# A change to a kernel

A Trainium2 kernel in raw Bass. Each change is traced through the code before it is run; then its result is given, and at the end why.

## The inputs

From the reference program:

~~~python
kernel_name = 'mk_xattn_ffn_d1_seqx_r8_5ac541'
~~~

The reference program's inputs, by name, type and shape:

~~~text
x: float32 [8, 56, 256]
ctx_2048: float32 [8, 1500, 256]
mask_BxSx4224_bf0: bool [8, 56, 528]
L0_xattn_wq: float32 [256, 256]
L0_xattn_wk: float32 [256, 256]
L0_xattn_wv: float32 [256, 256]
L0_xattn_wo: float32 [256, 256]
L0_ffn_router_w: float32 [8, 256]
L0_ffn_gate_w: float32 [8, 512, 256]
L0_ffn_up_w: float32 [8, 512, 256]
L0_ffn_down_w: float32 [8, 256, 512]
~~~

## The kernel

This version passes the check below.

~~~python
from contextlib import ExitStack
import numpy as np
import concourse.bass as bass
from concourse import mybir
F32 = mybir.dt.float32
F32R = mybir.dt.float32r
I32 = mybir.dt.int32
ALU = mybir.AluOpType
ACT = mybir.ActivationFunctionType
AXX = mybir.AxisListType.X
P = 128
B, SQ, D = 8, 56, 256
KV = 1500
E, I = 8, 512
HALF = P // 2
PAIRS = B // 2
KD = D // P
CH = 12
CP = KV // CH
SB = 3
SC = KV // SB
GC = CH // SB
BANK = 512
TOK = B * SQ
PT = 2 * SQ
IC = I // P
UNITS = E * IC
GW = KD * I
WCOLS = 2 * GW + IC * D
PIECES = [slice(0, 704), slice(704, 1376), slice(1376, 2 * GW), slice(2 * GW, WCOLS)]
TSLOTS, NSLOTS = 3, 4
SCALE = 1.0 / 16.0
EPS = 1e-5
TOP_P = 0.9
MASKED = -3.0e38
IDENT_STEPS, CONSTS = 2, 10
def build(nc, x, wproj, rw, ctx_t, ctx_n, wffn, out):
    with ExitStack() as ctx:
        def sb(name, shape, dt=F32):
            return ctx.enter_context(nc.sbuf_tensor(name, shape, dt))
        def pb(name, cols):
            return ctx.enter_context(nc.psum_tensor(name, [P, cols], F32))
        def sem(name):
            return ctx.enter_context(nc.semaphore(name))
        scores = pb("scores", SB * BANK)
        tail = pb("tail", BANK)
        ptb = [pb(f"ptb{i}", BANK) for i in range(2)]
        ob = pb("ob", BANK)
        mb = pb("mb", BANK)
        gate_ps = [scores[:, 0:TOK], scores[:, 2 * BANK:2 * BANK + TOK]]
        up_ps = [scores[:, BANK:BANK + TOK], tail[:, 0:TOK]]
        y_ps = [ptb[0][:, 0:TOK], ptb[1][:, 0:TOK]]
        wb_ps = ob[:, 0:TOK]
        x2T_cols = tail[:, P:3 * P].rearrange("p (k t) -> p k t", k=KD)
        logit_cols = tail[:, 3 * P:3 * P + E]
        ring = [sb(f"ring{i}", [P, WCOLS]) for i in range(TSLOTS)]
        rows = [sb(f"rows{i}", [P, CH * D]) for i in range(NSLOTS)]
        whi = [sb(f"whi{i}", [P, WCOLS], F32R) for i in range(2)]
        wlo = [sb(f"wlo{i}", [P, WCOLS], F32R) for i in range(2)]
        x0 = sb("x0", [P, PAIRS, D])
        x1 = sb("x1", [P, PAIRS, D])
        xn = sb("xn", [P, PAIRS, D])
        xnT = sb("xnT", [P, KD, PAIRS * P])
        qT = sb("qT", [P, KD, PAIRS * P])
        kT = sb("kT", [P, KD, PAIRS * P])
        vn = sb("vn", [P, PAIRS, D])
        wp = sb("wp", [P, 4, KD, D])
        rws = sb("rws", [P, KD, E])
        probs = sb("probs", [P, KV + P])
        probsT = sb("probsT", [P, (CH + 1) * P])
        tails = sb("tails", [P, P])
        on = sb("on", [P, D])
        oT = sb("oT", [P, D])
        x2T = sb("x2T", [P, KD, P])
        x2hi = sb("x2hi", [P, KD, TOK], F32R)
        x2lo = sb("x2lo", [P, KD, TOK], F32R)
        hhi = [sb(f"hhi{i}", [P, TOK], F32R) for i in range(2)]
        hlo = [sb(f"hlo{i}", [P, TOK], F32R) for i in range(2)]
        ident = sb("ident", [P, P])
        mask = sb("mask", [P, P])
        below = sb("below", [P, E, E])
        self32 = x1[0:2 * E, :, :].rearrange("r n d -> r (n d)").rearrange("r (e m) -> r e m", e=E)
        sel = sb("sel", [2 * E, E, P], F32R)
        w16 = sb("w16", [P, PAIRS, 2 * E], F32R)
        w16T = sb("w16T", [2 * E, TOK], F32R)
        stats = sb("stats", [P, PAIRS, 6])
        mv = sb("mv", [P, PAIRS, 2])
        nr = sb("nr", [P, 5, PAIRS])
        mx = sb("mx", [P, 4 * PAIRS])
        nm = sb("nm", [P, PAIRS])
        rs = sb("rs", [P, 4 * PAIRS])
        rsum = sb("rsum", [P, PAIRS])
        rinv = sb("rinv", [P, PAIRS])
        rt = sb("rt", [P, PAIRS, 8])
        pr = sb("pr", [P, PAIRS, E])
        rex = sb("rex", [P, E])
        sil = [rows[0][:, i * BANK:i * BANK + TOK] for i in range(2)]
        sw = [rows[0][:, (2 + i) * BANK:(2 + i) * BANK + TOK] for i in range(2)]
        hid = [rows[0][:, (4 + i) * BANK:(4 + i) * BANK + TOK] for i in range(2)]
        wbs = [rows[1][:, i * BANK:i * BANK + TOK] for i in range(2)]
        fin = rows[1][:, 2 * BANK:2 * BANK + PAIRS * D].rearrange("p (n d) -> p n d", n=PAIRS)
        cmp = sb("cmp", [P, 3, E, E])
        before = sb("before", [P, E, 2, E])
        pn = sb("pn", [P, E])
        rw8 = sb("rw8", [P, E])
        x_in, wp_in, rw_in = sem("x_in"), sem("wp_in"), sem("rw_in")
        ring_in = [sem(f"ring_in{i}") for i in range(TSLOTS)]
        rows_in = [sem(f"rows_in{i}") for i in range(NSLOTS)]
        consts_ready, sel_ready = sem("consts_ready"), sem("sel_ready")
        dve_step = sem("dve_step")
        xn_ready, xnT_ps, xnT_act, xnT_dve = sem("xn_ready"), sem("xnT_ps"), sem("xnT_act"), sem("xnT_dve")
        proj_ps, proj_act, proj_dve = sem("proj_ps"), sem("proj_act"), sem("proj_dve")
        score_ps, tail_ps, negmax_ready, exp_done = sem("score_ps"), sem("tail_ps"), sem("negmax_ready"), sem("exp_done")
        pt_ps, pt_act, pt_dve, pv_ps = sem("pt_ps"), sem("pt_act"), sem("pt_dve"), sem("pv_ps")
        on_ready, oT_ps, oT_ready, wo_ps = sem("on_ready"), sem("oT_ps"), sem("oT_ready"), sem("wo_ps")
        x1_ready, xn2_ready, x2T_ps = sem("x1_ready"), sem("xn2_ready"), sem("x2T_ps")
        x2f_ready, x2hi_ready, x2lo_ready = sem("x2f_ready"), sem("x2hi_ready"), sem("x2lo_ready")
        logit_ps, rmax_ready, rexp_done, w16_ready = sem("logit_ps"), sem("rmax_ready"), sem("rexp_done"), sem("w16_ready")
        w16T_ps, w16T_ready, wb_ps_ready, wb_ready = sem("w16T_ps"), sem("w16T_ready"), sem("wb_ps_ready"), sem("wb_ready")
        gate_ready, up_ready, silu_done = sem("gate_ready"), sem("up_ready"), sem("silu_done")
        sw_done, hid_done, hhi_done, hlo_done = sem("sw_done"), sem("hid_done"), sem("hhi_done"), sem("hlo_done")
        whi_done, wlo0_done, wlo_done, down_done = sem("whi_done"), sem("wlo0_done"), sem("wlo_done"), sem("down_done")
        yT_act, yT_dve, y_ps_ready, fin_ready = sem("yT_act"), sem("yT_dve"), sem("y_ps_ready"), sem("fin_ready")
        out_done = sem("out_done")
        block = ctx.enter_context(nc.Block())
        def score_bank(j):
            return scores[:, j * BANK:j * BANK + SC]
        def ring_arrived(eng, item):
            eng.wait_ge(ring_in[item % TSLOTS], 16 * (item // TSLOTS + 1))
        def rows_arrived(eng, b):
            eng.wait_ge(rows_in[b % NSLOTS], 16 * (b // NSLOTS + 1))
        def halves(ap):
            return ap.rearrange("p k (h s) -> p k h s", h=2)[:, :, :, 0:SQ]
        def wcol(e, j):
            g = [slice(k * I + j * P, k * I + (j + 1) * P) for k in range(KD)]
            u = [slice(GW + k * I + j * P, GW + k * I + (j + 1) * P) for k in range(KD)]
            d = [slice(2 * GW + j * D + m * P, 2 * GW + j * D + (m + 1) * P) for m in range(KD)]
            return g, u, d
        @block.sync
        def _(sp):
            sp.dma_start(x0[:, :, :], x).then_inc(x_in, 16)
            sp.dma_start(wp[:, :, :, :], wproj).then_inc(wp_in, 16)
            sp.dma_start(rws[:, :, :], rw).then_inc(rw_in, 16)
            def load_columns(b):
                if b >= TSLOTS:
                    sp.wait_ge(score_ps, SB * ((b - TSLOTS) // 2 + 1))
                sp.dma_start(ring[b % TSLOTS][:, 0:KD * KV], ctx_t[b]).then_inc(ring_in[b % TSLOTS], 16)
            def load_rows(b):
                if b >= NSLOTS:
                    sp.wait_ge(pv_ps, (b - NSLOTS) // 2 + 1)
                sp.dma_start(rows[b % NSLOTS][:, :], ctx_n[b]).then_inc(rows_in[b % NSLOTS], 16)
            for m in range(PAIRS + 1):
                for b in (2 * m, 2 * m + 1):
                    if m < PAIRS:
                        load_columns(b)
                for b in (2 * m - 2, 2 * m - 1):
                    if m >= 1:
                        load_rows(b)
            for e in range(E):
                item = B + e
                if e < TSLOTS:
                    sp.wait_ge(score_ps, SB * ((item - TSLOTS) // 2 + 1))
                else:
                    sp.wait_ge(whi_done, IC * (e - TSLOTS + 1))
                    if e == TSLOTS:
                        sp.wait_ge(wlo0_done, IC)
                    else:
                        sp.wait_ge(wlo_done, IC * (e - TSLOTS))
                sp.dma_start(ring[item % TSLOTS][:, :], wffn[e]).then_inc(ring_in[item % TSLOTS], 16)
            for n in range(PAIRS):
                sp.wait_ge(fin_ready, n + 1)
                sp.dma_start(out[2 * n], fin[0:SQ, n, :]).then_inc(out_done, 16)
            sp.wait_ge(out_done, 16 * B)
        @block.gpsimd
        def _(pool):
            built = [0]
            def made(ins):
                built[0] += 1
                ins.then_inc(consts_ready, 1)
                pool.wait_ge(consts_ready, built[0])
            made(pool.memset(ident[:, :], 0.0))
            made(pool.affine_select(out=ident[:, :], in_=ident[:, :], compare_op=ALU.not_equal, fill=1.0, base=0,
                                    pattern=[[-1, P]], channel_multiplier=1))
            made(pool.memset(mask[:, :], MASKED))
            made(pool.memset(mask[0:HALF, 0:SQ], 0.0))
            made(pool.memset(mask[HALF:P, HALF:HALF + SQ], 0.0))
            made(pool.memset(below[:, :, :], 0.0))
            made(pool.affine_select(out=below[:, :, :], in_=below[:, :, :], compare_op=ALU.is_ge, fill=1.0, base=0,
                                    pattern=[[-1, E], [1, E]], channel_multiplier=0))
            made(pool.memset(self32, 0.0))
            for part in range(2):
                made(pool.affine_select(out=self32, in_=self32, compare_op=ALU.not_equal, fill=1.0, base=-part * E,
                                        pattern=[[-1, E], [0, P]], channel_multiplier=1))
            assert built[0] == CONSTS
            ring_arrived(pool, B)
            for j in range(IC):
                pool.wait_ge(whi_done, j + 1)
                c = PIECES[j]
                pool.tensor_tensor(wlo[0][:, c], ring[B % TSLOTS][:, c], whi[0][:, c].bitcast(F32),
                                   ALU.subtract).then_inc(wlo0_done, 1)
        @block.scalar
        def _(act):
            def split_hi(e, j):
                if j == 0:
                    ring_arrived(act, B + e)
                if e >= 2:
                    act.wait_ge(*((up_ready, IC * (e - 1)) if j < IC - 1 else (down_done, IC * (e - 1))))
                c = PIECES[j]
                act.copy(whi[e % 2][:, c], ring[(B + e) % TSLOTS][:, c]).then_inc(whi_done, 1)
            act.wait_ge(xnT_ps, 1)
            act.copy(xnT[:, 0, :], ptb[0][:, :]).then_inc(xnT_act, 1)
            for i, (dst, src) in enumerate(((qT[:, 0, :], ob), (kT[:, 0, :], ptb[0]), (vn[:, 0:2, :], ob))):
                act.wait_ge(proj_ps, 2 * i + 1)
                act.activation(dst, src[:, :], ACT.Copy, scale=SCALE if i == 0 else 1.0).then_inc(proj_act, 1)
            for m in range(PAIRS + 3):
                n, o, x, r = m, m - 1, m - 2, m - 3
                if 0 <= r:
                    act.wait_ge(rmax_ready, r + 1)
                    act.activation(pr[:, r, :], logit_cols, ACT.Exp, bias=rt[:, r, 0:1],
                                   accum_out=rt[:, r, 1:2]).then_inc(rexp_done, 1)
                if n < PAIRS:
                    act.wait_ge(negmax_ready, n + 1)
                    if n >= 1:
                        act.wait_ge(pt_ps, 4 * n)
                    for j in range(SB):
                        act.activation(probs[:, j * SC:(j + 1) * SC], score_bank(j), ACT.Exp, bias=nm[:, n:n + 1],
                                       accum_out=rs[:, 4 * n + j:4 * n + j + 1]).then_inc(exp_done, 1)
                    act.activation(probs[:, KV:KV + P], tails[:, :], ACT.Exp, bias=nm[:, n:n + 1],
                                   accum_out=rs[:, 4 * n + 3:4 * n + 4]).then_inc(exp_done, 1)
                if m == PAIRS:
                    for j in range(IC):
                        split_hi(0, j)
                if n < PAIRS:
                    for j in (0, 2):
                        act.wait_ge(pt_ps, 4 * n + j + 1)
                        if n >= 1 and j == 0:
                            act.wait_ge(pv_ps, n)
                        act.copy(probsT[0:CP, j * BANK:(j + 1) * BANK], ptb[0][0:CP, :]).then_inc(pt_act, 1)
                if 0 <= x < PAIRS:
                    act.wait_ge(x2T_ps, x + 1)
                    if x >= 1:
                        act.wait_ge(logit_ps, x)
                    act.copy(x2T[:, :, :], x2T_cols).then_inc(x2f_ready, 1)
                    act.copy(x2hi[:, :, x * PT:(x + 1) * PT].rearrange("p k (h s) -> p k h s", h=2),
                             halves(x2T_cols)).then_inc(x2hi_ready, 1)
                if 0 <= o < PAIRS:
                    act.wait_ge(oT_ps, o + 1)
                    if o >= 1:
                        act.wait_ge(wo_ps, o)
                    act.copy(oT[:, :], mb[:, 0:D]).then_inc(oT_ready, 1)
            act.wait_ge(w16T_ps, 1)
            act.copy(w16T[:, :].rearrange("r (n h s) -> r n h s", n=PAIRS, h=2),
                     halves(mb[0:2 * E, :].rearrange("r (n t) -> r n t", n=PAIRS))).then_inc(w16T_ready, 1)
            act.wait_ge(wb_ps_ready, 1)
            act.copy(wbs[0], wb_ps).then_inc(wb_ready, 1)
            for e in range(E):
                for j in range(IC):
                    u = IC * e + j
                    act.wait_ge(gate_ready, u + 1)
                    if u >= 2:
                        act.wait_ge(sw_done, u - 1)
                    act.activation(sil[u % 2], gate_ps[u % 2], ACT.Silu).then_inc(silu_done, 1)
                    act.wait_ge(hid_done, u + 1)
                    if u >= 2:
                        act.wait_ge(down_done, u - 1)
                    act.copy(hhi[u % 2][:, :], hid[u % 2]).then_inc(hhi_done, 1)
                    if e + 1 < E:
                        split_hi(e + 1, j)
                        if j == 2:
                            act.wait_ge(wb_ps_ready, e + 2)
                            if e >= 1:
                                act.wait_ge(sw_done, IC * e)
                            act.copy(wbs[(e + 1) % 2], wb_ps).then_inc(wb_ready, 1)
            act.wait_ge(down_done, UNITS)
            act.copy(halves(xnT[:, 0, :].rearrange("p (n t) -> p n t", n=PAIRS)),
                     y_ps[0].rearrange("p (n h s) -> p n h s", n=PAIRS, h=2)).then_inc(yT_act, 1)
            for n in range(PAIRS):
                act.wait_ge(fin_ready, n + 1)
                act.dma_start(out[2 * n + 1], fin[HALF:HALF + SQ, n, :]).then_inc(out_done, 16)
            act.wait_ge(out_done, 16 * B)
        @block.vector
        def _(dve):
            steps = [0]
            def link(ins):
                steps[0] += 1
                ins.then_inc(dve_step, 1)
                dve.wait_ge(dve_step, steps[0])
            def layernorm(src, lo, hi, ready):
                for n in range(lo, hi):
                    ins = dve.bn_stats(stats[:, n, :], src[:, n, :])
                link(ins)
                for n in range(lo, hi):
                    ins = dve.bn_aggr(mv[:, n, :], stats[:, n, :])
                link(ins)
                z, s = nr[:, 3, lo:hi], nr[:, 4, lo:hi]
                link(dve.tensor_scalar(nr[:, 0, lo:hi], mv[:, lo:hi, 1], EPS, 64.0, ALU.add, ALU.mult))
                ins = dve.tensor_scalar(z.bitcast(I32), nr[:, 0, lo:hi].bitcast(I32), -0.5,
                                        float(0x5F3759DF - 2 ** 31), ALU.mult, ALU.add)
                dve.tensor_scalar(nr[:, 1, lo:hi], mv[:, lo:hi, 1], EPS, 16.0, ALU.add, ALU.mult)
                link(dve.tensor_scalar(nr[:, 2, lo:hi], mv[:, lo:hi, 1], EPS, 4.0, ALU.add, ALU.mult))
                for i in range(3):
                    v = nr[:, i, lo:hi]
                    if hi - lo == 1:
                        link(dve.scalar_tensor_tensor(s, z, v, z, ALU.mult, ALU.mult))
                    else:
                        link(dve.tensor_tensor(s, z, z, ALU.mult))
                        link(dve.tensor_tensor(s, s, v, ALU.mult))
                    link(dve.scalar_tensor_tensor(z, s, -3.0, z, ALU.add, ALU.mult))
                for n in range(lo, hi):
                    dve.tensor_scalar(xn[:, n, :], src[:, n, :], mv[:, n, 0:1], z[:, n - lo:n - lo + 1],
                                      ALU.subtract, ALU.mult).then_inc(ready, 1)
            dve.wait_ge(x_in, 16)
            layernorm(x0, 0, PAIRS, xn_ready)
            dve.wait_ge(xnT_ps, 2)
            dve.tensor_copy(xnT[:, 1, :], ptb[1][:, :]).then_inc(xnT_dve, 1)
            dve.wait_ge(proj_ps, 2)
            dve.tensor_scalar(qT[:, 1, :], mb[:, :], SCALE, None, ALU.mult).then_inc(proj_dve, 1)
            dve.wait_ge(consts_ready, CONSTS)
            dve.tensor_copy(sel[:, :, :], self32).then_inc(sel_ready, 1)
            def router_max(r):
                dve.wait_ge(logit_ps, r + 1)
                dve.tensor_reduce(rt[:, r, 0:1], logit_cols, AXX, ALU.max, negate=True).then_inc(rmax_ready, 1)
            def router_weights(r):
                dve.wait_ge(rexp_done, r + 1)
                p, total = pr[:, r, :], rt[:, r, 1:2]
                pf = p.rearrange("q (a f) -> q a f", a=1).broadcast_to([P, E, E])
                pe = p.rearrange("q (f a) -> q f a", a=1).broadcast_to([P, E, E])
                dve.tensor_tensor(cmp[:, 0], pf, pe, ALU.is_gt)
                dve.tensor_tensor(cmp[:, 1], pf, pe, ALU.is_equal)
                dve.reciprocal(rt[:, r, 2:3], total)
                dve.tensor_scalar(rt[:, r, 3:4], total, TOP_P, None, ALU.mult)
                link(dve.tensor_tensor(cmp[:, 2], below[:, :, :], pf, ALU.mult))
                dve.tensor_tensor(before[:, :, 0, :], cmp[:, 0], pf, ALU.mult)
                dve.tensor_scalar(pn[:, :], p, rt[:, r, 2:3], None, ALU.mult)
                link(dve.tensor_tensor(before[:, :, 1, :], cmp[:, 1], cmp[:, 2], ALU.mult))
                link(dve.tensor_reduce(rex[:, :], before[:, :, :, :].rearrange("q e a f -> q e (a f)"), AXX, ALU.add))
                link(dve.scalar_tensor_tensor(rw8[:, :], rex[:, :], rt[:, r, 3:4], pn[:, :], ALU.is_le, ALU.mult))
                link(dve.tensor_copy(w16[:, r, 0:E], rw8[:, :]))
                dve.tensor_tensor(w16[:, r, E:2 * E], rw8[:, :], w16[:, r, 0:E].bitcast(F32),
                                  ALU.subtract).then_inc(w16_ready, 1)
            for m in range(PAIRS + 3):
                n, o, x, r = m, m - 1, m - 2, m - 3
                if n < PAIRS:
                    for j in range(SB):
                        dve.wait_ge(score_ps, SB * n + j + 1)
                        dve.tensor_reduce(mx[:, 4 * n + j:4 * n + j + 1], score_bank(j), AXX, ALU.max)
                if 0 <= r:
                    router_max(r)
                if n < PAIRS:
                    if n == 0:
                        dve.wait_ge(proj_ps, 4)
                        dve.tensor_copy(kT[:, 1, :], ptb[1][:, :]).then_inc(proj_dve, 1)
                        dve.wait_ge(proj_ps, 6)
                        dve.tensor_copy(vn[:, 2:4, :], mb[:, :]).then_inc(proj_dve, 1)
                    dve.wait_ge(tail_ps, n + 1)
                    if n >= 1:
                        dve.wait_ge(exp_done, 4 * n)
                    link(dve.tensor_tensor(tails[:, :], tail[:, 0:P], mask[:, :], ALU.add))
                    link(dve.tensor_reduce(mx[:, 4 * n + 3:4 * n + 4], tails[:, :], AXX, ALU.max))
                    dve.tensor_reduce(nm[:, n:n + 1], mx[:, 4 * n:4 * n + 4], AXX, ALU.max,
                                      negate=True).then_inc(negmax_ready, 1)
                if 0 <= x < PAIRS:
                    dve.wait_ge(wo_ps, x + 1)
                    dve.tensor_tensor(x1[:, x, :], x0[:, x, :], mb[:, D:2 * D], ALU.add).then_inc(x1_ready, 1)
                    dve.wait_ge(x1_ready, x + 1)
                    layernorm(x1, x, x + 1, xn2_ready)
                if 0 <= r:
                    router_weights(r)
                if 0 <= o < PAIRS:
                    dve.wait_ge(exp_done, 4 * o + 4)
                    link(dve.tensor_reduce(rsum[:, o:o + 1], rs[:, 4 * o:4 * o + 4], AXX, ALU.add))
                    link(dve.reciprocal(rinv[:, o:o + 1], rsum[:, o:o + 1]))
                    dve.wait_ge(pv_ps, o + 1)
                    if o >= 1:
                        dve.wait_ge(oT_ps, o)
                    dve.tensor_scalar(on[:, :], ob[:, 0:D], rinv[:, o:o + 1], None, ALU.mult).then_inc(on_ready, 1)
                if n < PAIRS:
                    dve.wait_ge(pt_ps, 4 * n + 2)
                    if n >= 1:
                        dve.wait_ge(pv_ps, n)
                    dve.tensor_copy(probsT[0:CP, BANK:2 * BANK], ptb[1][0:CP, :]).then_inc(pt_dve, 1)
                    dve.wait_ge(pt_ps, 4 * n + 4)
                    dve.tensor_copy(probsT[:, CH * P:(CH + 1) * P], ptb[1][:, 0:P]).then_inc(pt_dve, 1)
                if 0 <= x < PAIRS:
                    dve.wait_ge(x2hi_ready, x + 1)
                    dve.tensor_tensor(x2lo[:, :, x * PT:(x + 1) * PT].rearrange("p k (h s) -> p k h s", h=2),
                                      halves(x2T_cols),
                                      x2hi[:, :, x * PT:(x + 1) * PT].bitcast(F32).rearrange("p k (h s) -> p k h s", h=2),
                                      ALU.subtract).then_inc(x2lo_ready, 1)
            for e in range(E):
                for j in range(IC):
                    u = IC * e + j
                    if j == 0:
                        dve.wait_ge(wb_ready, e + 1)
                    dve.wait_ge(silu_done, u + 1)
                    dve.tensor_tensor(sw[u % 2], sil[u % 2], wbs[e % 2], ALU.mult).then_inc(sw_done, 1)
                    dve.wait_ge(sw_done, u + 1)
                    dve.wait_ge(up_ready, u + 1)
                    dve.tensor_tensor(hid[u % 2], sw[u % 2], up_ps[u % 2], ALU.mult).then_inc(hid_done, 1)
                    dve.wait_ge(hhi_done, u + 1)
                    if u >= 2:
                        dve.wait_ge(down_done, u - 1)
                    dve.tensor_tensor(hlo[u % 2][:, :], hid[u % 2], hhi[u % 2][:, :].bitcast(F32),
                                      ALU.subtract).then_inc(hlo_done, 1)
                    if e + 1 < E:
                        dve.wait_ge(whi_done, IC * (e + 1) + j + 1)
                        c = PIECES[j]
                        dve.tensor_tensor(wlo[(e + 1) % 2][:, c], ring[(B + e + 1) % TSLOTS][:, c],
                                          whi[(e + 1) % 2][:, c].bitcast(F32), ALU.subtract).then_inc(wlo_done, 1)
            dve.wait_ge(down_done, UNITS)
            dve.tensor_copy(halves(xnT[:, 1, :].rearrange("p (n t) -> p n t", n=PAIRS)),
                            y_ps[1].rearrange("p (n h s) -> p n h s", n=PAIRS, h=2)).then_inc(yT_dve, 1)
            for n in range(PAIRS):
                src = (scores[:, n * BANK:n * BANK + D] if n < SB else tail[:, 0:D])
                dve.wait_ge(y_ps_ready, n + 1)
                dve.tensor_tensor(fin[:, n, :], x1[:, n, :], src, ALU.add).then_inc(fin_ready, 1)
        @block.tensor
        def _(pe):
            mm = nc.tensor.matmul
            def transpose(dst, src, last=None):
                ins = nc.tensor.transpose(dst, src, ident[0:src.shape[0], 0:src.shape[0]])
                if last is not None:
                    ins.then_inc(last, 1)
            pe.wait_ge(consts_ready, IDENT_STEPS)
            pe.wait_ge(xn_ready, PAIRS)
            for k in range(KD):
                for n in range(PAIRS):
                    transpose(ptb[k][:, n * P:(n + 1) * P], xn[:, n, k * P:(k + 1) * P],
                              xnT_ps if n == PAIRS - 1 else None)
            pe.wait_ge(wp_in, 16)
            pe.wait_ge(xnT_act, 1)
            pe.wait_ge(xnT_dve, 1)
            def project_columns(w, banks):
                for m in range(KD):
                    for k in range(KD):
                        ins = mm(banks[m][:, :], wp[:, w, k, m * P:(m + 1) * P], xnT[:, k, :], start=k == 0,
                                 stop=k == KD - 1)
                    ins.then_inc(proj_ps, 1)
            project_columns(0, (ob, mb))
            def project_keys_values():
                pe.wait_ge(proj_act, 1)
                pe.wait_ge(proj_dve, 1)
                project_columns(1, ptb)
                for n in range(PAIRS):
                    for k in range(KD):
                        ins = mm((ob if n < 2 else mb)[:, (n % 2) * D:(n % 2 + 1) * D], xnT[:, k, n * P:(n + 1) * P],
                                 wp[:, 2, k, :], start=k == 0, stop=k == KD - 1)
                    if n % 2:
                        ins.then_inc(proj_ps, 1)
            def logits(r):
                pe.wait_ge(x2f_ready, r + 1)
                pe.wait_ge(x2lo_ready, r + 1)
                if r == 0:
                    pe.wait_ge(rw_in, 16)
                for k in range(KD):
                    ins = mm(logit_cols, x2T[:, k, :], rws[:, k, :], start=k == 0, stop=k == KD - 1)
                ins.then_inc(logit_ps, 1)
            def split_ready(e, pieces):
                pe.wait_ge(whi_done, IC * e + pieces)
                pe.wait_ge(*((wlo0_done, pieces) if e == 0 else (wlo_done, IC * (e - 1) + pieces)))
            def gate_up(u):
                e, j = u // IC, u % IC
                g, up, _ = wcol(e, j)
                if j == 0:
                    split_ready(e, IC - 1)
                for dst, cols, ready, freed in ((gate_ps, g, gate_ready, silu_done), (up_ps, up, up_ready, hid_done)):
                    if u >= 2:
                        pe.wait_ge(freed, u - 1)
                    n = 0
                    for k in range(KD):
                        for w, xx in ((whi, x2hi), (whi, x2lo), (wlo, x2hi)):
                            ins = mm(dst[u % 2], w[e % 2][:, cols[k]], xx[:, k, :], start=n == 0, stop=n == 3 * KD - 1)
                            n += 1
                    ins.then_inc(ready, 1)
            def down(u):
                e, j = u // IC, u % IC
                _, _, d = wcol(e, j)
                if j == 0:
                    split_ready(e, IC)
                pe.wait_ge(hhi_done, u + 1)
                pe.wait_ge(hlo_done, u + 1)
                for m in range(KD):
                    for i, (w, h) in enumerate(((whi, hhi), (whi, hlo), (wlo, hhi))):
                        ins = mm(y_ps[m], w[e % 2][:, d[m]], h[u % 2][:, :], start=u == 0 and i == 0,
                                 stop=u == UNITS - 1 and i == 2)
                ins.then_inc(down_done, 1)
            def weight_rows(e):
                if e >= 1:
                    pe.wait_ge(wb_ready, e)
                mm(wb_ps, sel[:, e, :], w16T[:, :], start=True, stop=True).then_inc(wb_ps_ready, 1)
            for m in range(PAIRS + 3):
                n, o, x, r = m, m - 1, m - 2, m - 3
                if n < PAIRS:
                    if n == 0:
                        pe.wait_ge(proj_act, 1)
                        pe.wait_ge(proj_dve, 1)
                    else:
                        pe.wait_ge(exp_done, 4 * n - 1)
                    ring_arrived(pe, 2 * n)
                    ring_arrived(pe, 2 * n + 1)
                    for j in range(SB):
                        for k in range(KD):
                            for h in range(2):
                                ins = mm(scores[h * HALF:(h + 1) * HALF, j * BANK:j * BANK + SC],
                                         qT[:, k, n * P + h * HALF:n * P + (h + 1) * HALF],
                                         ring[(2 * n + h) % TSLOTS][:, k * KV + j * SC:k * KV + (j + 1) * SC],
                                         start=k == 0, stop=k == KD - 1, tile_position=(0, h * HALF))
                        ins.then_inc(score_ps, 1)
                if 0 <= r:
                    logits(r)
                if 0 <= x < PAIRS:
                    pe.wait_ge(oT_ready, x + 1)
                    for k in range(KD):
                        ins = mm(mb[:, D:2 * D], oT[:, k * P:(k + 1) * P], wp[:, 3, k, :], start=k == 0, stop=k == KD - 1)
                    ins.then_inc(wo_ps, 1)
                if n < PAIRS:
                    if n == 0:
                        project_keys_values()
                        pe.wait_ge(proj_act, 2)
                        pe.wait_ge(proj_dve, 2)
                    if 0 <= x:
                        pe.wait_ge(x2lo_ready, x)
                    if 0 <= r:
                        pe.wait_ge(rexp_done, r + 1)
                    for k in range(KD):
                        ins = mm(tail[:, 0:P], qT[:, k, n * P:(n + 1) * P], kT[:, k, n * P:(n + 1) * P],
                                 start=k == 0, stop=k == KD - 1)
                    ins.then_inc(tail_ps, 1)
                if 0 <= o < PAIRS:
                    if o == 0:
                        pe.wait_ge(proj_act, 3)
                    else:
                        pe.wait_ge(on_ready, o)
                    for c in range(CH):
                        j = c // GC
                        if c % GC == 0:
                            if j % 2:
                                pe.wait_ge(pt_dve, 2 * o + 1)
                            else:
                                pe.wait_ge(pt_act, 2 * o + j // 2 + 1)
                        if c == 0:
                            rows_arrived(pe, 2 * o)
                            rows_arrived(pe, 2 * o + 1)
                        for h in range(2):
                            mm(ob[h * HALF:(h + 1) * HALF, 0:D], probsT[0:CP, c * P + h * HALF:c * P + (h + 1) * HALF],
                               rows[(2 * o + h) % NSLOTS][0:CP, c * D:(c + 1) * D], start=c == 0, stop=False,
                               tile_position=(0, h * HALF), skip_group_check=True)
                    pe.wait_ge(pt_dve, 2 * o + 2)
                    if o == 0:
                        pe.wait_ge(proj_dve, 3)
                    mm(ob[:, 0:D], probsT[:, CH * P:(CH + 1) * P], vn[:, o, :], start=False, stop=True,
                       skip_group_check=True).then_inc(pv_ps, 1)
                if n < PAIRS:
                    for j in range(SB + 1):
                        g = 4 * n + j
                        pe.wait_ge(exp_done, g + 1)
                        if g >= 2:
                            pe.wait_ge(pt_dve if j % 2 else pt_act, g // 2)
                        if j < SB:
                            for i in range(GC):
                                c = GC * j + i
                                transpose(ptb[j % 2][0:CP, i * P:(i + 1) * P], probs[:, c * CP:(c + 1) * CP],
                                          pt_ps if i == GC - 1 else None)
                        else:
                            transpose(ptb[j % 2][:, 0:P], probs[:, KV:KV + P], pt_ps)
                if 0 <= x < PAIRS:
                    pe.wait_ge(xn2_ready, x + 1)
                    if x >= 1:
                        pe.wait_ge(rexp_done, x)
                    for k in range(KD):
                        transpose(x2T_cols[:, k, :], xn[:, x, k * P:(k + 1) * P], x2T_ps if k == KD - 1 else None)
                if 0 <= o < PAIRS:
                    pe.wait_ge(on_ready, o + 1)
                    if o == 0:
                        pe.wait_ge(proj_dve, 3)
                    else:
                        pe.wait_ge(x1_ready, o)
                    for k in range(KD):
                        transpose(mb[:, k * P:(k + 1) * P], on[:, k * P:(k + 1) * P], oT_ps if k == KD - 1 else None)
            gate_up(0)
            pe.wait_ge(rexp_done, PAIRS)
            gate_up(1)
            pe.wait_ge(w16_ready, PAIRS)
            for n in range(PAIRS):
                transpose(mb[0:2 * E, n * P:(n + 1) * P], w16[:, n, :].bitcast(F32), w16T_ps if n == PAIRS - 1 else None)
            pe.wait_ge(w16T_ready, 1)
            pe.wait_ge(sel_ready, 1)
            weight_rows(0)
            down(0)
            for u in range(2, UNITS):
                gate_up(u)
                down(u - 1)
                if u % IC == 2 and u // IC + 1 < E:
                    weight_rows(u // IC + 1)
            down(UNITS - 1)
            pe.wait_ge(yT_act, 1)
            pe.wait_ge(yT_dve, 1)
            for n in range(PAIRS):
                dst = scores[:, n * BANK:n * BANK + D] if n < SB else tail[:, 0:D]
                for k in range(KD):
                    transpose(dst[:, k * P:(k + 1) * P], xnT[:, k, n * P:(n + 1) * P], y_ps_ready if k == KD - 1 else None)
def kernel(x, ctx_2048, mask_BxSx4224_bf0, L0_xattn_wq, L0_xattn_wk, L0_xattn_wv, L0_xattn_wo,
           L0_ffn_router_w, L0_ffn_gate_w, L0_ffn_up_w, L0_ffn_down_w):
    import concourse.bacc as bacc
    from concourse.bass_utils import run_bass_kernel_spmd
    x = np.asarray(x)
    ctx = np.asarray(ctx_2048)
    xp = np.zeros((2, HALF, PAIRS, D), x.dtype)
    xp[:, :SQ] = x.reshape(PAIRS, 2, SQ, D).transpose(1, 2, 0, 3)
    proj = np.stack([np.asarray(w).T.reshape(KD, P, D).transpose(1, 0, 2)
                     for w in (L0_xattn_wq, L0_xattn_wk, L0_xattn_wv, L0_xattn_wo)], axis=1)
    router = np.asarray(L0_ffn_router_w).T.reshape(KD, P, E).transpose(1, 0, 2)
    ctx_t = ctx.reshape(B, CP, CH, KD, P).transpose(0, 4, 3, 2, 1).reshape(B, P, KD * KV)
    ctx_n = np.zeros((B, P, CH * D), ctx.dtype)
    ctx_n[:, :CP] = ctx.reshape(B, CP, CH * D)
    def width_first(w):
        return np.asarray(w).transpose(0, 2, 1).reshape(E, KD, P, I).transpose(0, 2, 1, 3).reshape(E, P, GW)
    down = np.asarray(L0_ffn_down_w).transpose(0, 2, 1).reshape(E, IC, P, D).transpose(0, 2, 1, 3).reshape(E, P, IC * D)
    wffn = np.concatenate([width_first(L0_ffn_gate_w), width_first(L0_ffn_up_w), down], axis=2)
    arrays = {"xp": xp.reshape(P, PAIRS, D), "wproj": proj, "router": router,
              "ctx_t": ctx_t, "ctx_n": ctx_n, "wffn": wffn}
    arrays = {k: np.ascontiguousarray(v) for k, v in arrays.items()}
    nc = bacc.Bacc("TRN2", target_bir_lowering=False, num_devices=1)
    args = [nc.dram_tensor(k, v.shape, mybir.dt.from_np(v.dtype), kind="ExternalInput").ap() for k, v in arrays.items()]
    args.append(nc.dram_tensor("out", (B, SQ, D), F32, kind="ExternalOutput").ap())
    build(nc, *args)
    result = run_bass_kernel_spmd(nc, [arrays], core_ids=[0])
    return result.results[0]["out"]
~~~

## The check

Each version is built for the chip and then run in the instruction-level simulator with its race detector on. The run must end, and the outputs must be finite and agree with the reference within bounds. A version can fail by a data race, a semaphore race, a deadlock, NaN or inf, wrong values, a read of memory that it has not written, or a refusal by the build. The simulator fills memory that was never written with NaN and refuses most reads of bytes that still belong to an earlier tile.

## Change 1, to the kernel above

~~~diff
--- before.py
+++ after.py
@@ -27,8 +27,10 @@
 UNITS = E * IC
 GW = KD * I
 WCOLS = 2 * GW + IC * D
-PIECES = [slice(0, 704), slice(704, 1376), slice(1376, 2 * GW), slice(2 * GW, WCOLS)]
+PIECES = [slice(j * WCOLS // IC, (j + 1) * WCOLS // IC) for j in range(IC)]
+EARLY = 3
 TSLOTS, NSLOTS = 3, 4
+HT = TOK // 2
 SCALE = 1.0 / 16.0
 EPS = 1e-5
 TOP_P = 0.9
@@ -48,9 +50,9 @@
         ob = pb("ob", BANK)
         mb = pb("mb", BANK)
         gate_ps = [scores[:, 0:TOK], scores[:, 2 * BANK:2 * BANK + TOK]]
-        up_ps = [scores[:, BANK:BANK + TOK], tail[:, 0:TOK]]
+        up_ps = [scores[:, BANK:BANK + TOK], ob[:, 0:TOK]]
         y_ps = [ptb[0][:, 0:TOK], ptb[1][:, 0:TOK]]
-        wb_ps = ob[:, 0:TOK]
+        wb_ps = tail[:, 0:TOK]
         x2T_cols = tail[:, P:3 * P].rearrange("p (k t) -> p k t", k=KD)
         logit_cols = tail[:, 3 * P:3 * P + E]
         ring = [sb(f"ring{i}", [P, WCOLS]) for i in range(TSLOTS)]
@@ -167,10 +169,11 @@
                     else:
                         sp.wait_ge(wlo_done, IC * (e - TSLOTS))
                 sp.dma_start(ring[item % TSLOTS][:, :], wffn[e]).then_inc(ring_in[item % TSLOTS], 16)
-            for n in range(PAIRS):
-                sp.wait_ge(fin_ready, n + 1)
-                sp.dma_start(out[2 * n], fin[0:SQ, n, :]).then_inc(out_done, 16)
-            sp.wait_ge(out_done, 16 * B)
+            out_v = out.rearrange("(n h) s d -> h s n d", h=2)
+            for n in (0, 2):
+                sp.wait_ge(fin_ready, n + 2)
+                sp.dma_start(out_v[0, :, n:n + 2, :], fin[0:SQ, n:n + 2, :]).then_inc(out_done, 16)
+            sp.wait_ge(out_done, 16 * PAIRS)
         @block.gpsimd
         def _(pool):
             built = [0]
@@ -204,14 +207,17 @@
                 if j == 0:
                     ring_arrived(act, B + e)
                 if e >= 2:
-                    act.wait_ge(*((up_ready, IC * (e - 1)) if j < IC - 1 else (down_done, IC * (e - 1))))
+                    act.wait_ge(*((up_ready, IC * (e - 1)) if j < EARLY else (down_done, IC * (e - 1))))
                 c = PIECES[j]
                 act.copy(whi[e % 2][:, c], ring[(B + e) % TSLOTS][:, c]).then_inc(whi_done, 1)
-            act.wait_ge(xnT_ps, 1)
-            act.copy(xnT[:, 0, :], ptb[0][:, :]).then_inc(xnT_act, 1)
-            for i, (dst, src) in enumerate(((qT[:, 0, :], ob), (kT[:, 0, :], ptb[0]), (vn[:, 0:2, :], ob))):
+            for h in range(2):
+                c = slice(h * D, (h + 1) * D)
+                act.wait_ge(xnT_ps, 2 * h + 1)
+                act.copy(xnT[:, 0, c], ptb[0][:, c]).then_inc(xnT_act, 1)
+            for i, (dst, src) in enumerate(((qT[:, 0, :], ob[:, :]), (kT[:, 0, :], scores[:, 0:BANK]))):
                 act.wait_ge(proj_ps, 2 * i + 1)
-                act.activation(dst, src[:, :], ACT.Copy, scale=SCALE if i == 0 else 1.0).then_inc(proj_act, 1)
+                act.activation(dst, src, ACT.Copy,
+                               scale=SCALE if i == 0 else 1.0).then_inc(proj_act, 1)
             for m in range(PAIRS + 3):
                 n, o, x, r = m, m - 1, m - 2, m - 3
                 if 0 <= r:
@@ -227,6 +233,9 @@
                                        accum_out=rs[:, 4 * n + j:4 * n + j + 1]).then_inc(exp_done, 1)
                     act.activation(probs[:, KV:KV + P], tails[:, :], ACT.Exp, bias=nm[:, n:n + 1],
                                    accum_out=rs[:, 4 * n + 3:4 * n + 4]).then_inc(exp_done, 1)
+                    if n == 0:
+                        act.wait_ge(proj_ps, 5)
+                        act.copy(vn[:, 0:2, :], ob[:, :]).then_inc(proj_act, 1)
                 if m == PAIRS:
                     for j in range(IC):
                         split_hi(0, j)
@@ -248,6 +257,13 @@
                     if o >= 1:
                         act.wait_ge(wo_ps, o)
                     act.copy(oT[:, :], mb[:, 0:D]).then_inc(oT_ready, 1)
+            def silu(u):
+                act.wait_ge(gate_ready, u + 1)
+                if u >= 2:
+                    act.wait_ge(sw_done, u - 1)
+                act.activation(sil[u % 2], gate_ps[u % 2], ACT.Silu).then_inc(silu_done, 1)
+            silu(0)
+            silu(1)
             act.wait_ge(w16T_ps, 1)
             act.copy(w16T[:, :].rearrange("r (n h s) -> r n h s", n=PAIRS, h=2),
                      halves(mb[0:2 * E, :].rearrange("r (n t) -> r n t", n=PAIRS))).then_inc(w16T_ready, 1)
@@ -256,10 +272,8 @@
             for e in range(E):
                 for j in range(IC):
                     u = IC * e + j
-                    act.wait_ge(gate_ready, u + 1)
                     if u >= 2:
-                        act.wait_ge(sw_done, u - 1)
-                    act.activation(sil[u % 2], gate_ps[u % 2], ACT.Silu).then_inc(silu_done, 1)
+                        silu(u)
                     act.wait_ge(hid_done, u + 1)
                     if u >= 2:
                         act.wait_ge(down_done, u - 1)
@@ -269,15 +283,16 @@
                         if j == 2:
                             act.wait_ge(wb_ps_ready, e + 2)
                             if e >= 1:
-                                act.wait_ge(sw_done, IC * e)
+                                act.wait_ge(hid_done, IC * e)
                             act.copy(wbs[(e + 1) % 2], wb_ps).then_inc(wb_ready, 1)
             act.wait_ge(down_done, UNITS)
             act.copy(halves(xnT[:, 0, :].rearrange("p (n t) -> p n t", n=PAIRS)),
                      y_ps[0].rearrange("p (n h s) -> p n h s", n=PAIRS, h=2)).then_inc(yT_act, 1)
-            for n in range(PAIRS):
-                act.wait_ge(fin_ready, n + 1)
-                act.dma_start(out[2 * n + 1], fin[HALF:HALF + SQ, n, :]).then_inc(out_done, 16)
-            act.wait_ge(out_done, 16 * B)
+            out_v = out.rearrange("(n h) s d -> h s n d", h=2)
+            for n in (0, 2):
+                act.wait_ge(fin_ready, n + 2)
+                act.dma_start(out_v[1, :, n:n + 2, :], fin[HALF:HALF + SQ, n:n + 2, :]).then_inc(out_done, 16)
+            act.wait_ge(out_done, 16 * PAIRS)
         @block.vector
         def _(dve):
             steps = [0]
@@ -310,11 +325,16 @@
                     dve.tensor_scalar(xn[:, n, :], src[:, n, :], mv[:, n, 0:1], z[:, n - lo:n - lo + 1],
                                       ALU.subtract, ALU.mult).then_inc(ready, 1)
             dve.wait_ge(x_in, 16)
-            layernorm(x0, 0, PAIRS, xn_ready)
-            dve.wait_ge(xnT_ps, 2)
-            dve.tensor_copy(xnT[:, 1, :], ptb[1][:, :]).then_inc(xnT_dve, 1)
+            for h in range(2):
+                layernorm(x0, 2 * h, 2 * h + 2, xn_ready)
+            for h in range(2):
+                c = slice(h * D, (h + 1) * D)
+                dve.wait_ge(xnT_ps, 2 * h + 2)
+                dve.tensor_copy(xnT[:, 1, c], ptb[1][:, c]).then_inc(xnT_dve, 1)
             dve.wait_ge(proj_ps, 2)
             dve.tensor_scalar(qT[:, 1, :], mb[:, :], SCALE, None, ALU.mult).then_inc(proj_dve, 1)
+            dve.wait_ge(proj_ps, 4)
+            dve.tensor_copy(kT[:, 1, :], scores[:, BANK:2 * BANK]).then_inc(proj_dve, 1)
             dve.wait_ge(consts_ready, CONSTS)
             dve.tensor_copy(sel[:, :, :], self32).then_inc(sel_ready, 1)
             def router_max(r):
@@ -347,11 +367,6 @@
                 if 0 <= r:
                     router_max(r)
                 if n < PAIRS:
-                    if n == 0:
-                        dve.wait_ge(proj_ps, 4)
-                        dve.tensor_copy(kT[:, 1, :], ptb[1][:, :]).then_inc(proj_dve, 1)
-                        dve.wait_ge(proj_ps, 6)
-                        dve.tensor_copy(vn[:, 2:4, :], mb[:, :]).then_inc(proj_dve, 1)
                     dve.wait_ge(tail_ps, n + 1)
                     if n >= 1:
                         dve.wait_ge(exp_done, 4 * n)
@@ -359,6 +374,9 @@
                     link(dve.tensor_reduce(mx[:, 4 * n + 3:4 * n + 4], tails[:, :], AXX, ALU.max))
                     dve.tensor_reduce(nm[:, n:n + 1], mx[:, 4 * n:4 * n + 4], AXX, ALU.max,
                                       negate=True).then_inc(negmax_ready, 1)
+                    if n == 0:
+                        dve.wait_ge(proj_ps, 6)
+                        dve.tensor_copy(vn[:, 2:4, :], mb[:, :]).then_inc(proj_dve, 1)
                 if 0 <= x < PAIRS:
                     dve.wait_ge(wo_ps, x + 1)
                     dve.tensor_tensor(x1[:, x, :], x0[:, x, :], mb[:, D:2 * D], ALU.add).then_inc(x1_ready, 1)
@@ -390,13 +408,13 @@
             for e in range(E):
                 for j in range(IC):
                     u = IC * e + j
+                    dve.wait_ge(silu_done, u + 1)
+                    dve.wait_ge(up_ready, u + 1)
+                    dve.tensor_tensor(sw[u % 2], sil[u % 2], up_ps[u % 2], ALU.mult).then_inc(sw_done, 1)
+                    dve.wait_ge(sw_done, u + 1)
                     if j == 0:
                         dve.wait_ge(wb_ready, e + 1)
-                    dve.wait_ge(silu_done, u + 1)
-                    dve.tensor_tensor(sw[u % 2], sil[u % 2], wbs[e % 2], ALU.mult).then_inc(sw_done, 1)
-                    dve.wait_ge(sw_done, u + 1)
-                    dve.wait_ge(up_ready, u + 1)
-                    dve.tensor_tensor(hid[u % 2], sw[u % 2], up_ps[u % 2], ALU.mult).then_inc(hid_done, 1)
+                    dve.tensor_tensor(hid[u % 2], sw[u % 2], wbs[e % 2], ALU.mult).then_inc(hid_done, 1)
                     dve.wait_ge(hhi_done, u + 1)
                     if u >= 2:
                         dve.wait_ge(down_done, u - 1)
@@ -422,26 +440,30 @@
                 if last is not None:
                     ins.then_inc(last, 1)
             pe.wait_ge(consts_ready, IDENT_STEPS)
-            pe.wait_ge(xn_ready, PAIRS)
-            for k in range(KD):
+            for h in range(2):
+                pe.wait_ge(xn_ready, 2 * h + 2)
+                for k in range(KD):
+                    for n in (2 * h, 2 * h + 1):
+                        transpose(ptb[k][:, n * P:(n + 1) * P], xn[:, n, k * P:(k + 1) * P], xnT_ps if n % 2 else None)
+            pe.wait_ge(wp_in, 16)
+            for w, banks in ((0, (ob[:, :], mb[:, :])), (1, (scores[:, 0:BANK], scores[:, BANK:2 * BANK]))):
+                for h in range(2):
+                    c = slice(h * D, (h + 1) * D)
+                    if w == 0:
+                        pe.wait_ge(xnT_act, h + 1)
+                        pe.wait_ge(xnT_dve, h + 1)
+                    for m in range(KD):
+                        for k in range(KD):
+                            ins = mm(banks[m][:, c], wp[:, w, k, m * P:(m + 1) * P], xnT[:, k, c], start=k == 0,
+                                     stop=k == KD - 1)
+                        if h == 1:
+                            ins.then_inc(proj_ps, 1)
+            def project_values():
                 for n in range(PAIRS):
-                    transpose(ptb[k][:, n * P:(n + 1) * P], xn[:, n, k * P:(k + 1) * P],
-                              xnT_ps if n == PAIRS - 1 else None)
-            pe.wait_ge(wp_in, 16)
-            pe.wait_ge(xnT_act, 1)
-            pe.wait_ge(xnT_dve, 1)
-            def project_columns(w, banks):
-                for m in range(KD):
-                    for k in range(KD):
-                        ins = mm(banks[m][:, :], wp[:, w, k, m * P:(m + 1) * P], xnT[:, k, :], start=k == 0,
-                                 stop=k == KD - 1)
-                    ins.then_inc(proj_ps, 1)
-            project_columns(0, (ob, mb))
-            def project_keys_values():
-                pe.wait_ge(proj_act, 1)
-                pe.wait_ge(proj_dve, 1)
-                project_columns(1, ptb)
-                for n in range(PAIRS):
+                    if n == 0:
+                        pe.wait_ge(proj_act, 1)
+                    if n == 2:
+                        pe.wait_ge(proj_dve, 1)
                     for k in range(KD):
                         ins = mm((ob if n < 2 else mb)[:, (n % 2) * D:(n % 2 + 1) * D], xnT[:, k, n * P:(n + 1) * P],
                                  wp[:, 2, k, :], start=k == 0, stop=k == KD - 1)
@@ -458,24 +480,26 @@
             def split_ready(e, pieces):
                 pe.wait_ge(whi_done, IC * e + pieces)
                 pe.wait_ge(*((wlo0_done, pieces) if e == 0 else (wlo_done, IC * (e - 1) + pieces)))
-            def gate_up(u):
+            def gate_up(u, tokens=slice(0, TOK)):
                 e, j = u // IC, u % IC
                 g, up, _ = wcol(e, j)
                 if j == 0:
-                    split_ready(e, IC - 1)
-                for dst, cols, ready, freed in ((gate_ps, g, gate_ready, silu_done), (up_ps, up, up_ready, hid_done)):
+                    split_ready(e, EARLY)
+                for dst, cols, ready, freed in ((gate_ps, g, gate_ready, silu_done), (up_ps, up, up_ready, sw_done)):
                     if u >= 2:
                         pe.wait_ge(freed, u - 1)
                     n = 0
                     for k in range(KD):
                         for w, xx in ((whi, x2hi), (whi, x2lo), (wlo, x2hi)):
-                            ins = mm(dst[u % 2], w[e % 2][:, cols[k]], xx[:, k, :], start=n == 0, stop=n == 3 * KD - 1)
+                            ins = mm(dst[u % 2][:, tokens], w[e % 2][:, cols[k]], xx[:, k, tokens], start=n == 0,
+                                     stop=n == 3 * KD - 1)
                             n += 1
-                    ins.then_inc(ready, 1)
+                    if tokens.stop == TOK:
+                        ins.then_inc(ready, 1)
             def down(u):
                 e, j = u // IC, u % IC
                 _, _, d = wcol(e, j)
-                if j == 0:
+                if j == 1:
                     split_ready(e, IC)
                 pe.wait_ge(hhi_done, u + 1)
                 pe.wait_ge(hlo_done, u + 1)
@@ -492,8 +516,8 @@
                 n, o, x, r = m, m - 1, m - 2, m - 3
                 if n < PAIRS:
                     if n == 0:
-                        pe.wait_ge(proj_act, 1)
-                        pe.wait_ge(proj_dve, 1)
+                        pe.wait_ge(proj_act, 2)
+                        pe.wait_ge(proj_dve, 2)
                     else:
                         pe.wait_ge(exp_done, 4 * n - 1)
                     ring_arrived(pe, 2 * n)
@@ -513,11 +537,10 @@
                     for k in range(KD):
                         ins = mm(mb[:, D:2 * D], oT[:, k * P:(k + 1) * P], wp[:, 3, k, :], start=k == 0, stop=k == KD - 1)
                     ins.then_inc(wo_ps, 1)
-                if n < PAIRS:
-                    if n == 0:
-                        project_keys_values()
-                        pe.wait_ge(proj_act, 2)
-                        pe.wait_ge(proj_dve, 2)
+                if x == PAIRS - 1:
+                    gate_up(0, slice(0, HT))
+                    gate_up(1, slice(0, HT))
+                if n < PAIRS:
                     if 0 <= x:
                         pe.wait_ge(x2lo_ready, x)
                     if 0 <= r:
@@ -526,6 +549,8 @@
                         ins = mm(tail[:, 0:P], qT[:, k, n * P:(n + 1) * P], kT[:, k, n * P:(n + 1) * P],
                                  start=k == 0, stop=k == KD - 1)
                     ins.then_inc(tail_ps, 1)
+                    if n == 0:
+                        project_values()
                 if 0 <= o < PAIRS:
                     if o == 0:
                         pe.wait_ge(proj_act, 3)
@@ -577,14 +602,14 @@
                         pe.wait_ge(x1_ready, o)
                     for k in range(KD):
                         transpose(mb[:, k * P:(k + 1) * P], on[:, k * P:(k + 1) * P], oT_ps if k == KD - 1 else None)
-            gate_up(0)
-            pe.wait_ge(rexp_done, PAIRS)
-            gate_up(1)
+            gate_up(0, slice(HT, TOK))
+            gate_up(1, slice(HT, TOK))
             pe.wait_ge(w16_ready, PAIRS)
             for n in range(PAIRS):
                 transpose(mb[0:2 * E, n * P:(n + 1) * P], w16[:, n, :].bitcast(F32), w16T_ps if n == PAIRS - 1 else None)
             pe.wait_ge(w16T_ready, 1)
             pe.wait_ge(sel_ready, 1)
+            pe.wait_ge(rexp_done, PAIRS)
             weight_rows(0)
             down(0)
             for u in range(2, UNITS):
~~~

### Trace

1. The diff in order.
- `PIECES` becomes four equal slices, with `EARLY = 3` and `HT = 224`.
- `up_ps[1]` moves from `tail` to `ob`, and `wb_ps` from `ob` to `tail`.
- Output leaves in four DMAs (SP and ACT, two each), with `out_done` target 64.
- `split_hi` uses `EARLY`.
- The ACT `xnT` copy is in halves, `kT` comes from `scores`, the `vn` copy is later, `silu(0)` and `silu(1)` are early, and the `wbs` reuse wait is on `hid_done`.
- DVE runs layernorm in two halves, copies `xnT` in halves, reads `kT` from `scores[:, BANK:2*BANK]`, and swaps the order of the `sw`/`hid` operands.
- PE does its transposes and projections by halves, `project_values`, `gate_up` with a token slice, `sw_done` freeing `up_ps`, `split_ready` at j == 1, and a moved `rexp_done` wait.

2. Pieces. WCOLS = 2048 + 1024 = 3072, so the pieces are 0:768, 768:1536, 1536:2304 and 2304:3072. Three pieces cover gate and up (0:2048) plus the down chunk j=0 (2048:2304). `gate_up` at j == 0 waits for three, so `down` at j == 0 has its weights. `down` at j == 1 waits for all four.
Can piece 2 be overwritten while expert e-2's down chunk 0 is still being read? `split_hi` waits `up_ready >= 4(e-1)`, which the last unit of e-2 sets. PE issued `down(4(e-2))` before that unit, and the Trainium skill's TensorE page says matmuls complete in program order. The overwrite is ordered. `wlo` follows `whi_done`, so the same ordering covers it.

3. FFN semaphores. At u=2 `gate_up` waits `sw_done >= 1`, and `sw(0)` is now the reader of `up_ps[0]`: matched. `hid` now reads `wbs`, so overwriting the slot last used by expert e-1 needs `hid_done >= 4e`, which is the new wait. At u=0 DVE computes `sw`, waits `sw_done 1`, then `wb_ready 1`. ACT does silu 0 and 1, `w16T`, then `wbs`; PE issues both second halves before the w16 transposes. No cycle arises. At u=31 no next split is requested.

4. Token halves. At m=5, x=3 and r=2, `logits(2)` has waited `x2f_ready 3` and `x2lo_ready 3`. Tokens 0:224 are pairs 0 and 1, which are present. `scores` was last read by the exps of n=3, covered by the `exp_done 16` wait at m=3. `ob` was last read by `on` for o=3, covered by `on_ready 4` at m=4. The second half's start clears bits of the bank but leaves data (the Trainium skill's PSUM page), and the first half is already complete, so its sums survive. `logits(3)` has waited for pairs 2 and 3. The ready increments occur only when stop == 448.

5. `wb_ps` in `tail` overlaps `logit_cols` (384:392). `rexp_done 4` precedes `weight_rows(0)`, and DVE's `router_max` precedes that exp. The x2T readers were covered by `logits(3)`. Later trips wait `wb_ready`. At the end `yT_act` follows ACT's last `wbs` copy. Closed.

6. Projections. `proj_ps` counts q 1, 2; k 3, 4; v 5, 6. ACT waits 1, 3, 5 and DVE 2, 4, 6. Scores wait 2 and 2, so the `kT` reads out of banks 0 and 1 finish before score matmuls overwrite them. `project_values` waits `proj_act 1` for `ob` and `proj_dve 1` for `mb`. PV waits `proj_act 3` and `proj_dve 3`. ACT's exps at m=0 depend on `tail_ps`, issued before `project_values`: no deadlock. For q, no reader of `ob` or `mb` starts before both halves are written, since the increment is only at h == 1.

7. Output. `out_v[h, :, n:n+2, :]` is [56, 2, 256] with batch 2n+h, matching `fin`. `fin_ready` is waited at 2 and 4. Four DMAs × 16 = 64 = 16 * PAIRS.

8. Layernorm halves. Ranges 0:2 and 2:4 use disjoint columns of `stats`, `mv` and `nr`, and `xn_ready` reaches 4. PE increments `xnT_ps` as (h0,k0)=1, (h0,k1)=2, (h1,k0)=3, (h1,k1)=4. ACT waits 1 and 3, DVE 2 and 4. Counts match, and the columns copied were written.

9. Banks in that same place. `ptb[0]` is one 2 KiB bank. After `xnT_ps >= 1` ACT runs `act.copy(xnT[:, 0, c], ptb[0][:, c])` on columns 0:256. PE's next trip waits only `pe.wait_ge(xn_ready, 2 * h + 2)` = 4, then writes `ptb[0]` columns 256:512. Does anything order the two? `xn_ready` comes from DVE, which waits for nothing from ACT before it. PE's first wait on `xnT_act` comes after all the transposes. Nothing orders them.

10. The same for `ptb[1]`. DVE's half-0 copy follows its second layernorm in its own queue, so it starts about when `xn_ready` reaches 4. That same increment releases PE to write (h1,k0) and then (h1,k1), the latter into `ptb[1]` columns 256:512. The DVE read of 0:256 is ordered neither before nor after that write, and here the two are also close in time. By the PSUM page, a TensorE write and a VectorE or ScalarE read in one bank and quadrant collide even at disjoint columns, so the distinct columns do not save it.

11. Before the change, every transpose finished filling `ptb[k]` before its reader started. Elsewhere, waits such as `pe.wait_ge(x1_ready, o)` guard `mb` although the halves differ, and x2T transposes wait `rexp_done`. The half-wise pipeline drops that whole-bank guard in this one place.

12. Weighing. Values, counts, slots and deadlocks all close. The first fault met is the start-up transposes of h=1 writing `ptb[0]` and `ptb[1]` while ACT and DVE read the first halves, unordered on every schedule. The doubt is whether the detector works by bank or only by bytes; the bytes themselves are disjoint. The forecast is a PSUM bank conflict.

Verdict before the run: it fails with a data race (chance of passing: 30 in 100).

### Result

The version failed with a data race.

~~~text
PsumBankConflict: PSUM bank conflict (core 0): PE WRITE(ptb0) and the earlier Activation READ(ptb0) both use PSUM bank 4, partitions 0-31, and nothing orders them: the earlier instruction is Activation instruction #1 and engine PE is only synchronized with Activation instructions through #0.
Prior Instruction I-148 : ACT TensorCopy wait:S[xnT_ps]>=1 out=[dt.float32@xnT_set:[[1024, 128], [1, 256]]] in=[dt.float32@ptb0_set:[[512, 128], [1, 256]]]  update:S[xnT_act]++1
Current Instruction I-1225 :  PE Matmult wait:S[xn_ready]>=4 out=[dt.float32@ptb0_set+256:[[512, 128], [1, 128]]] in=[dt.float32@ident_set:[[128, 128], [1, 128]], dt.float32@xn_set+512:[[1024, 128], [1, 128]]] start_tensor_calc=True stop_tensor_calc=True is_transpose=True tile_size=(128, 128) tile_position=(0, 0) 
~~~

## Trying a fix

Steps 9 and 10 found this. The message's PE Matmult (`ptb0_set+256`, `xn_ready` >= 4) is step 9's h=1 transpose; Activation instruction #1 is its `xnT_act` copy. The repair must order PE's second trip after both half-0 reads, `ptb[1]`'s included, by `xnT_act` and `xnT_dve` at 1.

~~~diff
--- before.py
+++ after.py
@@ -443,4 +443,7 @@
             for h in range(2):
                 pe.wait_ge(xn_ready, 2 * h + 2)
+                if h == 1:
+                    pe.wait_ge(xnT_act, 1)
+                    pe.wait_ge(xnT_dve, 1)
                 for k in range(KD):
                     for n in (2 * h, 2 * h + 1):
~~~

Both half-0 copies finish before the second trip writes either bank. They need only `xnT_ps` 1 and 2, which the first trip supplies, so the waits close no cycle, and no count changes. The projections keep their waits for both halves. Bank readers in the value projections, in `tail` and `ob` during the FFN, and before the final transposes also appear covered. The remaining risk is a later fault that this early stop hid. Chance of passing: 87 in 100.

The patched version passed the check.

The pass confirms that the two waits remove the conflict; the patched version was not run on a chip. It is a cure: both half-0 reads now precede the second trip. The overlap of that trip with these copies is given up. The `xnT_dve` wait is needed only before the k = 1 transposes. "must order" is too strong: `scores` bank 2 and `tail` are free then, so the second trip could write there instead. "need only" omits DVE's second layernorm, which stands before the `ptb[1]` copy in DVE's queue; it waits for nothing from PE, so there is still no cycle.

## Why change 1 failed

The Trainium skill's PSUM page gives the rule: semaphore-guard PSUM by bank and quadrant, not by address. Before the change PE had filled each bank of `ptb` before its reader was released, and PE wrote that bank again only after its waits on `xnT_act` and `xnT_dve`.

A chip would be harmed if the accesses coincide: that page measures an error status and mostly wrong read data, disjoint columns included. This kernel on a chip: not run.

The trace in hindsight. The forecast was right. Step 9 decided it. The doubt in step 12, whether the detector works by bank or by bytes, is settled: it reports a bank although the columns are disjoint. The second pair, in step 10 on `ptb[1]`, follows from the code but is not in the message; the patched version orders it with the `xnT_dve` wait, which no run tested alone. The passes given in steps 2 to 7 agree with the patched version's pass, which leaves those lines unchanged.

To carry over. When a PSUM fill and its evacuation are split into halves to pipeline them, check that the write of the second half and the other engine's read of the first half are ordered, or lie in different banks or quadrants; disjoint columns in one bank and quadrant do not separate two engines.
